# A change to a kernel

A Trainium2 kernel in raw Bass. Each change is traced through the code before it is run; then its result is given, and at the end why.

## The inputs

The reference program's inputs, by name, type and shape:

~~~text
x: float32 [1, 256, 256]
ctx_768: float32 [1, 4096, 192]
L0_xattn_Wq: float32 [256, 1024]
L0_xattn_Wk: float32 [192, 1024]
L0_xattn_Wv: float32 [192, 1024]
L0_xattn_Wo: float32 [1024, 256]
L0_xattn_bo: float32 [256]
L0_attn_w_attn: float32 [256, 288]
L0_attn_w_proj: float32 [256, 256]
L0_ffn_router_w: float32 [256, 8]
L0_ffn_router_b: float32 [8]
L0_ffn_routed_w1: float32 [8, 256, 128]
L0_ffn_routed_w3: float32 [8, 256, 128]
L0_ffn_routed_w2: float32 [8, 128, 256]
L0_ffn_shared_w1: float32 [2, 256, 128]
L0_ffn_shared_w3: float32 [2, 256, 128]
L0_ffn_shared_w2: float32 [2, 128, 256]
~~~

## The kernel

This version passes the check below. Parts that the changes do not touch are left out, as marked.

~~~python
from contextlib import ExitStack
import concourse.bass as bass
import numpy as np
from concourse import mybir
F32 = mybir.dt.float32
F16 = mybir.dt.float16
BF16 = mybir.dt.bfloat16
U32 = mybir.dt.uint32
ALU = mybir.AluOpType
ACT = mybir.ActivationFunctionType
AX_X = mybir.AxisListType.X
P = 128
N = 256
NQ = N // P
D = 256
DC = D // P
M = 4096
CD = 192
HEADS = 16
HD = 64
PAIRS = HEADS // 2
TILES = M // P
CHUNK = 512
CHUNKS = M // CHUNK
GROUP = 4
GROUPS = TILES // GROUP
RESTACK = 1024
RESTACKS = M // RESTACK
PROBS = 8
W_SCALE = 256.0
MAX_UNIT = 64.0
Q_SCALE = float(HD) ** -0.5
EPS = 1e-5
SHD = 16
SH8 = P // SHD
S_SCALE = float(SHD) ** -0.5
MASKED = -1e30
FILLS_0, FILLS = 4, 12
E = 8
ES = 2
EA = E + ES
H = 128
TE = NQ * EA
HEAD = 8
Q_STEP = 8
K_STEP = 9
MAX_STEP = 11
V_STEPS = (17, 19, 21, 23, 25, 29)
V_STEPS_FIRST = (17, 18, 19, 20, 22, 24, 27, 30)
M4_STEP = 27
ROWS_STEP = 29
MAXES = 2 * NQ * CHUNKS
IDENT_CONSTS, ZERO_CONSTS, QK_CONSTS, ALL_CONSTS = 6, 8, 10, 19
MAX_UNITS = float(np.array([MAX_UNIT] * 2, np.float16).view(np.float32)[0])
DVE_HI = (3, 5)
HI_LAG, LO_LAG = 2, 4
O_COLS = 2 * HD + 1
V_COLS = O_COLS + 1
P_SCALE = 64.0
POOL_K, POOL_V = 3, 7
COPIES = 4
A1, B1, A2, B2 = range(4)
def build(nc, x, ctx_main, ctx_tail, w_kv, w_q, w_o, bo, w_sq, w_sk, w_sv, w_proj, router_w,
          router_b, w1, w3, w2, out):
    with ExitStack() as stack:
        def sb(name, shape, dt):
            return stack.enter_context(nc.sbuf_tensor(name, shape, dt))
        def sem(name):
            return stack.enter_context(nc.semaphore(name))
# ... lines 70 to 111 left out
        head_rows = sb("head_rows", [P, SH8], F32)
# ... lines 113 to 119 left out
        sy = sb("sy", [P, NQ, D], F32)
        k_st_f32 = k_st[:, :, :].rearrange("p a m -> p (a m)").bitcast(F32)
        sp = k_st_f32[:, 0:12 * 512].rearrange("p (f n) -> p f n", n=512)
        sk_blocks = k_st_f32[:, 12 * 512:16 * 512].rearrange("p (h n) -> p h n", h=SH8)
        v_flat = v[:, :, :, :].rearrange("p t a n -> p (t a n)")
        yt = sb("yt", [P, DC, N], F32)
# ... lines 126 to 145 left out
        bank = [stack.enter_context(nc.psum_tensor(f"bank{i}", [P, 512], F32)) for i in range(8)]
        score_b = bank[0:2]
        out_b = (bank[2], bank[7])
        kv_b = bank[3:5]
        max_b = bank[5:7]
        x_loaded, bo_loaded, w_tail_loaded = sem("x_loaded"), sem("bo_loaded"), sem("w_tail_loaded")
        w2_loaded = sem("w2_loaded")
# ... lines 153 to 165 left out
        q_stacked = sem("q_stacked")
        scores_ready, probs_ready = sem("scores_ready"), sem("probs_ready")
        hi_ready, lo_ready = sem("hi_ready"), sem("lo_ready")
        lo_odd_ready = sem("lo_odd_ready")
        hi_weighed, lo_weighed = sem("hi_weighed"), sem("lo_weighed")
        out_taken, o_chain = sem("out_taken"), sem("o_chain")
        o_transposed, o_norm_t_ready = sem("o_transposed"), sem("o_norm_t_ready")
        copied = sem("copied")
        o_norm_ready, wo_ready, x_added = sem("o_norm_ready"), sem("wo_ready"), sem("x_added")
        var_ready, std_ready, xn_ready = sem("var_ready"), sem("std_ready"), sem("xn_ready")
        xt_psum, xt_ready = sem("xt_psum"), sem("xt_ready")
        sproj_ready, sproj_taken, sq_taken = sem("sproj_ready"), sem("sproj_taken"), sem("sq_taken")
        s_scores, s_neg, s_exp = sem("s_scores"), sem("s_neg"), sem("s_exp")
        s_pt, s_pt_hi, s_pt_lo, s_pv = sem("s_pt"), sem("s_pt_hi"), sem("s_pt_lo"), sem("s_pv")
        sy_ready, yt_psum, yt_ready, sproj_out = sem("sy_ready"), sem("yt_psum"), sem("yt_ready"), sem("sproj_out")
        var_tile_ready, inv_std_ready, xt3_psum, xt3_ready = sem("var_tile_ready"), sem("inv_std_ready"), sem("xt3_psum"), sem("xt3_ready")
        router_ready, gap_ready, gap_exp = sem("router_ready"), sem("gap_ready"), sem("gap_exp")
        h_ready, silu_ready, gated_ready = sem("h_ready"), sem("silu_ready"), sem("gated_ready")
        expert_out, expert_added = sem("expert_out"), sem("expert_added")
        dve_step = sem("dve_step")
        stored = sem("stored")
        block = stack.enter_context(nc.Block())
        def v_part(g, at):
            return v[:, GROUP * g:GROUP * (g + 1), :, at:at + HD].rearrange("p t a n -> p (t a) n")
        def kv_group(g):
            return kv_b[g % 2][:, :].rearrange("p (t n) -> p t n", n=HD)
        def raw_chunk(j):
            if j < 2:
                flat = probs[:, :, :].rearrange("p b n -> p (b n)")
            else:
                flat = v_f32
            at = (j % 2) * 2 * RESTACK
            return flat[:, at:at + RESTACK], flat[:, at + RESTACK:at + 2 * RESTACK]
        def wait_ctx_split(engine, j):
            engine.wait_ge(ctx_hi_ready, 2 * (j + 1))
            engine.wait_ge(ctx_lo_ready, min(j + 2, 4))
            if j > 0:
                engine.wait_ge(ctx_pool_lo, (1, 2, 4)[j - 1])
        def max_banks(former):
            return (*max_b,) if former else (*max_b, *score_b)
        def copy_buffer(m):
            return probs[:, PROBS - COPIES + m % COPIES, :]
        def wait_copy_used(engine, m):
            if m < CHUNKS - POOL_K:
                engine.wait_ge(k_lo_ready, POOL_K + m + 1)
            else:
                engine.wait_ge(v_lo_ready, POOL_K + m - CHUNKS + 1)
        def wait_lo(engine, p, t, last):
            if not last or t < HEAD:
                engine.wait_ge(lo_ready, p * TILES + t + 1)
            elif t % 2 == 0:
                engine.wait_ge(lo_ready, p * TILES + HEAD + (t - HEAD) // 2 + 1)
            else:
                engine.wait_ge(lo_odd_ready, (t - HEAD) // 2 + 1)
        def tokens(first, count):
            return slice(first, first + count)
        last_wo_b = (kv_b[0], out_b[0])
        def fill(f):
            if f < FILLS_0:
                return f // 2, 0, 4 * (f % 2), 4, P
            f -= FILLS_0
            return f // 4, 1, 2 * (f % 4), 2, 2 * P
        def gated(e):
            return ctx_hi[:, :].bitcast(F32)[:, (e % 16) * P:(e % 16 + 1) * P]
        def spt_of(f):
            if f < 8:
                both = v_flat[:, f * 1024:(f + 1) * 1024]
            else:
                both = (k_hi, k_lo)[(f - 8) // 2][:, ((f - 8) % 2) * 1024:((f - 8) % 2 + 1) * 1024]
            return both[:, 0:512], both[:, 512:1024]
        def repeated(ap, n):
            return ap.rearrange("p (a m) -> p a m", a=1).broadcast_to([ap.shape[0], n, ap.shape[1]])
        @block.sync
        def _(sp_q):
            sp_q.dma_start(x_in[:, :, :], x.rearrange("(h p) d -> p h d", p=P)).then_inc(x_loaded, 16)
            sp_q.dma_start(kv_raw[:, :], w_kv[0]).then_inc(kv_loaded, 16)
            def load_ctx(j):
                sl = tokens(RESTACK * j, RESTACK)
                main, tail = raw_chunk(j)
                sp_q.dma_start(main, ctx_main[:, sl]).then_inc(ctx_loaded[j], 16)
                sp_q.dma_start(tail[0:HD, :], ctx_tail[:, sl]).then_inc(ctx_loaded[j], 16)
                sp_q.dma_start(tail[HD:P, :], ctx_tail[:, sl]).then_inc(ctx_loaded[j], 16)
            load_ctx(0)
            sp_q.dma_start(q_raw[:, :, :], w_q[0]).then_inc(q_loaded, 16)
            load_ctx(1)
            sp_q.dma_start(bo_all[:, :], bo.rearrange("(a d) -> a d", a=1).broadcast_to([P, D])).then_inc(bo_loaded, 16)
            load_ctx(2)
            load_ctx(3)
# ... lines 254 to 257 left out
            def restack(g, parts, former_scores=None):
                sp_q.wait_ge(k_lo_ready, parts)
                sp_q.wait_ge(k_hi_ready, parts)
                if former_scores is not None:
                    sp_q.wait_ge(scores_ready, former_scores)
                sl = tokens(RESTACK * g, RESTACK)
                for rows, to, which, part in (
                    (slice(0, HD), slice(0, HD), A1, k_hi), (slice(0, HD), slice(0, HD), A2, k_hi),
                    (slice(HD, P), slice(HD, P), B1, k_hi), (slice(HD, P), slice(HD, P), B2, k_hi),
                    (slice(0, HD), slice(HD, P), A1, k_lo), (slice(HD, P), slice(0, HD), B1, k_lo),
                ):
                    sp_q.dma_start(k_st[to, which, sl], part[rows, sl]).then_inc(restacked[g], 16)
# ... lines 270 to 285 left out
                def now(value):
                    return sp_q.snap(sp_q.to_reg(value))
# ... lines 288 to 313 left out
            def const(ins):
                made[0] += 1
                ins.then_inc(consts, 1)
                pool.wait_ge(consts, made[0])
# ... lines 318 to 366 left out
            def step(p, t, first=False):
                pool.wait_ge(hi_ready, p * TILES + t + 1)
                if not first:
                    pool.wait_ge(lo_weighed, p * TILES + t + 1 - PROBS)
                pool.tensor_tensor(probs_lo[:, t % PROBS, :], probs[:, t % PROBS, :], probs_hi[:, t % PROBS, :],
                                   ALU.subtract).then_inc(lo_ready, 1)
# ... lines 373 to 381 left out
            def inverse_std(h, count):
                pool.wait_ge(var_tile_ready, count)
                pool.tensor_tensor(inv_std[:, h:h + 1], mean_var[:, h, 1:2], minus_half[:, :],
                                   ALU.pow).then_inc(inv_std_ready, 1)
# ... lines 386 to 392 left out
        def _(act):
# ... lines 394 to 397 left out
            def split_ctx(j):
                act.wait_ge(ctx_loaded[j], 48)
                sl = tokens(RESTACK * j, RESTACK)
                main, tail = raw_chunk(j)
                act.copy(ctx_hi[:, sl], main).then_inc(ctx_hi_ready, 1)
                act.copy(ctx_st[:, sl], tail).then_inc(ctx_hi_ready, 1)
            def step(p, t, first=False, last=False):
                act.wait_ge(scores_ready, p * TILES + t + 1)
                if not first:
                    wait_lo(act, p, t - PROBS, last)
                act.activation(probs[:, t % PROBS, :], score_b[t % 2][:, :], ACT.Exp).then_inc(probs_ready, 1)
                if last or (not first and t in DVE_HI):
                    return
                if not first:
                    act.wait_ge(hi_weighed, p * TILES + t + 1 - PROBS)
                    if t - 1 in DVE_HI:
                        act.wait_ge(hi_ready, p * TILES + t)
                act.activation(probs_hi[:, t % PROBS, :], score_b[t % 2][:, :], ACT.Exp).then_inc(hi_ready, 1)
            def copy(m, psum):
                if m == 0:
                    wait_ctx_split(act, 1)
                if m >= COPIES:
                    wait_copy_used(act, m - COPIES)
                act.activation(copy_buffer(m), psum[:, :], ACT.Copy, scale=1.0 / W_SCALE).then_inc(copied, 1)
            def prepare(n, t, former=True):
                if K_STEP <= t < K_STEP + CHUNKS:
                    c = t - K_STEP
                    act.wait_ge(kv_ready, n * (CHUNKS + GROUPS) + c + 1)
                    if former:
                        act.wait_ge(restacked[c // 2], n * 96)
# ... lines 428 to 433 left out
                if t in steps:
                    values(n, steps.index(t), former)
            def values(n, g, former=True):
                act.wait_ge(kv_ready, n * (CHUNKS + GROUPS) + CHUNKS + g + 1)
                if former:
                    act.wait_ge(lo_weighed, (n - 1) * TILES + GROUP * (g + 1))
                elif g == 0:
                    wait_ctx_split(act, RESTACKS - 1)
                act.activation(v_part(g, HD), kv_group(g), ACT.Copy, scale=1.0 / W_SCALE).then_inc(v_hi_ready, 1)
                if not former and g < POOL_V:
                    copy(CHUNKS - POOL_K + g, kv_b[g % 2])
# ... lines 445 to 454 left out
            with act.Fori(0, PAIRS - 1) as i:
                for t in range(HEAD, TILES):
                    step(i, t)
                    prepare(i + 1, t)
                values(i + 1, GROUPS - 2)
                for t in range(HEAD):
                    step(i + 1, t)
                    if t == 3:
                        values(i + 1, GROUPS - 1)
            for t in range(HEAD, TILES):
                step(PAIRS - 1, t, last=True)
            def take_queries(c, psum, made):
                act.wait_ge(sproj_ready, made)
                act.activation(sq[:, c, :], psum[:, 0:N], ACT.Copy, scale=S_SCALE).then_inc(sq_taken, 1)
            take_queries(0, kv_b[1], 2)
            for f in range(FILLS + 2):
                if f >= 2:
                    act.wait_ge(s_pt, f - 1)
                    act.copy(spt_of(f - 2)[0], bank[3 + f % 2][:, :]).then_inc(s_pt_hi, 1)
                if f < FILLS:
                    _, _, _, heads, keys = fill(f)
                    act.wait_ge(s_neg, f + 1)
                    for h in range(heads):
                        last = act.activation(sp[:, f, h * keys:(h + 1) * keys],
                                              bank[f % 3][:, h * keys:(h + 1) * keys], ACT.Exp,
                                              bias=sneg[:, f, h:h + 1])
                    last.then_inc(s_exp, 1)
                if f == 1:
                    take_queries(1, bank[5], 3)
            for s in range(TE):
                act.wait_ge(h_ready, s + 1)
                if s >= 2:
                    act.wait_ge(gated_ready, s - 1)
                act.activation(act_h[:, s % 2, :], bank[s % 3][:, 0:P], ACT.Silu).then_inc(silu_ready, 1)
        @block.vector
        def _(dve):
            chain = [0]
            def link(ins):
                chain[0] += 1
                ins.then_inc(dve_step, 1)
                dve.wait_ge(dve_step, chain[0])
            def split_weights(n, former=True):
                dve.wait_ge(kv_loaded, n * 16 + 16)
                if former:
                    dve.wait_ge(kv_ready, n * (CHUNKS + GROUPS))
                dve.tensor_scalar(kv_hi[:, :], kv_raw[:, :], W_SCALE, None, ALU.mult).then_inc(w_split, 1)
                dve.wait_ge(w_split, n * 2 + 1)
                dve.scalar_tensor_tensor(kv_lo[:, :], kv_raw[:, :], W_SCALE, kv_hi[:, :],
                                         ALU.mult, ALU.subtract).then_inc(w_split, 1)
            dve.wait_ge(x_loaded, 16)
            for h in range(NQ):
# ... lines 506 to 510 left out
            for h in range(NQ):
                dve.tensor_scalar(xn[:, h, :], x_in[:, h, :], mean_var[:, h, 0:1], inv_std[:, h:h + 1],
                                  ALU.subtract, ALU.mult).then_inc(xn_ready, 1)
            split_weights(0, False)
            dve.wait_ge(xt_psum, 1)
            dve.tensor_copy(xt[:, :, :].rearrange("p c n -> p (c n)"), out_b[0][:, :]).then_inc(xt_ready, 1)
            def split_ctx(j):
                sl = tokens(RESTACK * j, RESTACK)
                dve.wait_ge(ctx_loaded[j], 48)
                dve.wait_ge(ctx_hi_ready, 2 * j + 1)
                main, tail = raw_chunk(j)
                dve.tensor_tensor(ctx_lo[:, sl], main, ctx_hi[:, sl], ALU.subtract).then_inc(ctx_lo_ready, 1)
                if j == 0:
                    dve.wait_ge(ctx_hi_ready, 2)
                    dve.tensor_tensor(ctx_st[HD:P, sl], tail[HD:P, :], ctx_st[HD:P, sl],
                                      ALU.subtract).then_inc(ctx_lo_ready, 1)
            def split_queries(n, former=True):
                dve.wait_ge(q_ready, n + 1)
                if former:
                    dve.wait_ge(max_ready, n * MAXES)
                    dve.wait_ge(q_stacked, n * 6)
                dve.tensor_scalar(q_nat[:, 0, :], kv_b[1][:, 0:N], Q_SCALE, None, ALU.mult).then_inc(q_taken, 1)
                dve.wait_ge(q_taken, n * 2 + 1)
                dve.scalar_tensor_tensor(q_nat[:, 1, :], kv_b[1][:, 0:N], Q_SCALE, q_nat[:, 0, :],
                                         ALU.mult, ALU.subtract).then_inc(q_taken, 1)
            def prepare(n, t, former=True):
                if t == Q_STEP:
                    split_weights(n, former)
                    split_queries(n, former)
                def part_max(j):
                    dve.wait_ge(max_ready, n * MAXES + j + 1)
                    if former and j == 0:
                        dve.wait_ge(max4_ready, n)
                    dve.tensor_reduce(max_part[:, j % 4, j // 4:j // 4 + 1], max_banks(former)[j % len(max_banks(former))][:, :], AX_X,
                                      ALU.max).then_inc(max_taken, 1)
# ... lines 546 to 550 left out
                if K_STEP <= t < K_STEP + (CHUNKS if former else POOL_K):
# ... lines 552 to 556 left out
                    dve.scalar_tensor_tensor(k_lo[:, sl], kv_b[c % 2][:, :], 1.0 / W_SCALE, k_hi[:, sl],
                                             ALU.mult, ALU.subtract).then_inc(k_lo_ready, 1)
                if former and t - 1 in V_STEPS:
                    values(n, V_STEPS.index(t - 1))
                if maxes and former:
                    part_max(2 * (t - MAX_STEP) + 1)
                if t == M4_STEP:
# ... lines 564 to 569 left out
                    dve.tensor_scalar(neg_max[:, :], max4[:, :], -1.0 / MAX_UNIT, float(np.log(P_SCALE)) / MAX_UNIT,
                                      ALU.mult, ALU.add).then_inc(neg_max_ready, 1)
            def values(n, g):
                dve.wait_ge(v_hi_ready, n * GROUPS + g + 1)
                dve.scalar_tensor_tensor(v_part(g, 0), kv_group(g), 1.0 / W_SCALE, v_part(g, HD),
                                         ALU.mult, ALU.subtract).then_inc(v_lo_ready, 1)
            def stack_queries(n, former=True):
                if former:
                    dve.wait_ge(scores_ready, n * TILES)
                dve.wait_ge(q_taken, n * 2 + 2)
                dve.tensor_copy(q_st[0:HD, A1:B2 + 1:2, :], q_nat[0:HD, :, :]).then_inc(q_stacked, 1)
                dve.tensor_copy(q_st[HD:P, B1:B2 + 1:2, :], q_nat[HD:P, :, :]).then_inc(q_stacked, 1)
                dve.tensor_copy(q_st[HD:P, A1, :], q_nat[0:HD, 0, :]).then_inc(q_stacked, 1)
                dve.tensor_copy(q_st[0:HD, B1, :], q_nat[HD:P, 0, :]).then_inc(q_stacked, 1)
                dve.wait_ge(rows_ready, n + 1)
                dve.tensor_copy(q_st[HD:HD + 1, A2, :], max_b[0][HD:HD + 1, 0:N]).then_inc(q_stacked, 1)
                dve.tensor_copy(q_st[0:1, B2, :], max_b[0][0:1, 0:N]).then_inc(q_stacked, 1)
            def take_output(p):
                dve.wait_ge(lo_weighed, p * TILES + TILES)
                dve.wait_ge(x_added, p + 1)
                for a in range(2):
                    dve.tensor_copy(o_parts[:, a, :, :].rearrange("p h n -> p (h n)"),
                                    out_b[a][:, 0:NQ * O_COLS]).then_inc(out_taken, 1)
            def normalise(p):
                dve.wait_ge(out_taken, 2 * p)
                dve.reciprocal(inv_sum[:, :, :, :], o_parts[:, :, :, 2 * HD:2 * HD + 1]).then_inc(o_chain, 1)
                dve.tensor_tensor(o_both[:, :, :, :], o_parts[:, :, :, HD:2 * HD], o_parts[:, :, :, 0:HD],
                                  ALU.add).then_inc(o_chain, 1)
                dve.wait_ge(o_chain, 2 * p)
                dve.wait_ge(x_added, p)
                for a in range(2):
                    ins = dve.tensor_tensor(o_norm[:, :, a, :], o_both[:, a, :, :],
                                            inv_sum[:, a, :, :].broadcast_to([P, NQ, HD]), ALU.mult)
                ins.then_inc(o_norm_ready, 1)
            def take_transposed(p):
                dve.wait_ge(o_transposed, p)
                dve.tensor_copy(o_norm_t[:, :], kv_b[0][:, 0:N]).then_inc(o_norm_t_ready, 1)
            def add_output(p):
                dve.wait_ge(wo_ready, p)
                dve.wait_ge(x_added, p)
                dve.tensor_tensor(xs[:, :, :].rearrange("p h d -> p (h d)"), kv_b[1][:, :],
                                  xs[:, :, :].rearrange("p h d -> p (h d)"), ALU.add).then_inc(x_added, 1)
# ... lines 612 to 662 left out
            def add_and_measure(h, psum):
                link(dve.tensor_tensor(xs[:, h, :], psum[:, 0:D], xs[:, h, :], ALU.add))
                link(dve.bn_stats(stats[:, h, :], xs[:, h, :]))
                link(dve.bn_aggr(mean_var[:, h, :], stats[:, h, :]))
                dve.tensor_scalar(mean_var[:, h, 1:2], mean_var[:, h, 1:2], EPS, None,
                                  ALU.add).then_inc(var_tile_ready, 1)
            def normalise_tile(h, count):
                dve.wait_ge(inv_std_ready, count)
                dve.tensor_scalar(xn[:, h, :], xs[:, h, :], mean_var[:, h, 0:1], inv_std[:, h:h + 1],
                                  ALU.subtract, ALU.mult).then_inc(xn_ready, 1)
            def take_tile(to, h, psum, psum_ready, count, taken):
                dve.wait_ge(psum_ready, count)
                dve.tensor_copy(to[:, :, h * P:(h + 1) * P],
                                psum[:, 0:DC * P].rearrange("p (c n) -> p c n", c=DC)).then_inc(taken, 1)
            dve.wait_ge(x_added, PAIRS)
            for h in range(NQ):
                dve.wait_ge(wo_ready, PAIRS + h)
                add_and_measure(h, last_wo_b[h])
            for h in range(NQ):
                normalise_tile(h, h + 1)
            for h in range(NQ):
                take_tile(xt, h, bank[h], xt_psum, 2 + h, xt_ready)
            dve.wait_ge(sproj_ready, 1)
            dve.wait_ge(consts, ALL_CONSTS)
            dve.tensor_tensor(sk_blocks[:, :, :], repeated(max_b[0][:, 0:N], SH8),
                              head_rows[:, :].rearrange("p (h a) -> p h a", a=1).broadcast_to([P, SH8, N]),
                              ALU.mult).then_inc(sproj_taken, 1)
            dve.memset(sv_hi[:, :, SHD:SHD + 1], 1.0)
            dve.memset(sv_lo[:, :, SHD:SHD + 1], 0.0).then_inc(sproj_taken, 1)
            def take_values():
                dve.wait_ge(sproj_ready, 4)
                sv_psum = max_b[1][:, 0:NQ * SHD].rearrange("p (h n) -> p h n", h=NQ)
                link(dve.tensor_copy(sv_hi[:, :, 0:SHD], sv_psum))
                dve.tensor_tensor(sv_lo[:, :, 0:SHD], sv_psum, sv_hi[:, :, 0:SHD], ALU.subtract).then_inc(sproj_taken, 1)
            def negative_maxima(f):
                heads = fill(f)[3]
                dve.wait_ge(s_scores, f + 1)
                link(dve.tensor_reduce(smax[:, f, 0:heads], bank[f % 3][:, :].rearrange("p (h k) -> p h k", h=heads),
                                       AX_X, ALU.max))
                dve.tensor_scalar(sneg[:, f, 0:heads], smax[:, f, 0:heads], -1.0, float(np.log(P_SCALE)),
                                  ALU.mult, ALU.add).then_inc(s_neg, 1)
            def take_transposes(f):
                hi, lo = spt_of(f)
                dve.wait_ge(s_pt_hi, f + 1)
                dve.tensor_tensor(lo, bank[3 + f % 2][:, :], hi, ALU.subtract).then_inc(s_pt_lo, 1)
            def head_outputs(h):
                dve.wait_ge(s_pv, (FILLS_0, FILLS)[h])
                o = bank[6 + h][:, 0:HEADS * (SHD + 1)].rearrange("p (g n) -> p g n", n=SHD + 1)
                link(dve.reciprocal(sinv[:, h, :], o[:, :, SHD]))
                dve.tensor_tensor(sy[:, h, :].rearrange("p (g n) -> p g n", n=SHD), o[:, :, 0:SHD],
                                  sinv[:, h, :].rearrange("p (g a) -> p g a", a=1).broadcast_to([P, HEADS, SHD]),
                                  ALU.mult).then_inc(sy_ready, 1)
            def top_two(h):
                dve.wait_ge(router_ready, h + 1)
                link(dve.tensor_tensor(logits[:, h, :], bank[6][:, 0:E], router_b_sb[:, :], ALU.add))
                link(dve.max(top8[:, h, :], logits[:, h, :]))
                link(dve.max_index(top_at[:, h, :], top8[:, h, :], logits[:, h, :]))
                dve.tensor_copy(top_no[:, h, :], top_at[:, h, 0:2])
                dve.tensor_tensor(gap[:, h:h + 1], top8[:, h, 1:2], top8[:, h, 0:1], ALU.subtract).then_inc(gap_ready, 1)
            def gate_values(h):
                dve.wait_ge(gap_exp, h + 1)
                link(dve.tensor_scalar(e_gap1[:, h:h + 1], e_gap[:, h:h + 1], 1.0, None, ALU.add))
                link(dve.reciprocal(gate12[:, h, 0:1], e_gap1[:, h:h + 1]))
                link(dve.tensor_tensor(gate12[:, h, 1:2], gate12[:, h, 0:1], e_gap[:, h:h + 1], ALU.mult))
            def spread_gates(h):
                for k, to in enumerate((first_gate, second_gate)):
                    ins = dve.tensor_scalar(to[:, h, :], expert_no[:, :], top_no[:, h, k:k + 1], gate12[:, h, k:k + 1],
                                            ALU.is_equal, ALU.mult)
                link(ins)
                link(dve.tensor_tensor(gates[:, h, :], first_gate[:, h, :], second_gate[:, h, :], ALU.add))
            for f in range(FILLS + 2):
# ... lines 734 to 738 left out
                    take_transposes(f - 2)
                if f == FILLS_0 + 3:
                    head_outputs(0)
                if f == FILLS_0 + 4:
                    take_tile(yt, 0, bank[5], yt_psum, 1, yt_ready)
                if f == FILLS_0 + 5:
                    dve.wait_ge(sproj_out, 1)
                    add_and_measure(0, bank[5])
                if f == FILLS_0 + 6:
                    normalise_tile(0, NQ + 1)
                if f == FILLS_0 + 7:
                    take_tile(xt, 0, bank[5], xt3_psum, 1, xt3_ready)
            head_outputs(1)
            def gate_up(s):
                dve.wait_ge(silu_ready, s + 1)
                dve.tensor_tensor(gated(s), bank[s % 3][:, P:2 * P], act_h[:, s % 2, :], ALU.mult).then_inc(gated_ready, 1)
            def add_expert(s):
                h, e = s // EA, s % EA
                dve.wait_ge(expert_out, s + 1)
                o = bank[3 + s % 2][:, 0:D]
                if e < E:
                    ins = dve.scalar_tensor_tensor(xs[:, h, :], o, gates[:, h, e:e + 1], xs[:, h, :], ALU.mult, ALU.add)
                else:
                    ins = dve.tensor_tensor(xs[:, h, :], o, xs[:, h, :], ALU.add)
                ins.then_inc(expert_added, 1)
                dve.wait_ge(expert_added, s + 1)
            gate_up(0)
            top_two(0)
            gate_up(1)
            take_tile(yt, 1, bank[5], yt_psum, 2, yt_ready)
            gate_values(0)
            gate_up(2)
            spread_gates(0)
            for s in range(TE):
                add_expert(s)
                if s + 3 < TE:
                    gate_up(s + 3)
                if s == 0:
                    dve.wait_ge(sproj_out, 2)
                    add_and_measure(1, bank[5])
                if s == 1:
                    normalise_tile(1, NQ + 2)
                if s == 2:
                    take_tile(xt, 1, bank[5], xt3_psum, 2, xt3_ready)
                if s == 4:
                    top_two(1)
                if s == 5:
                    gate_values(1)
                if s == 6:
                    spread_gates(1)
        @block.tensor
        def _(pe):
            def transposes(to, src, ready, count, done):
                pe.wait_ge(ready, count)
                for c in range(DC):
                    for h in range(NQ):
                        ins = pe.transpose(to[:, c * N + h * P:c * N + (h + 1) * P], src[:, h, c * P:(c + 1) * P], ident[:, :])
                ins.then_inc(done, 1)
            def keep_warm(products, psum):
                for _ in range(products):
                    pe.matmul(psum[:, 0:P], ident_h[:, :], ident_h[:, :], start=True, stop=True)
# ... lines 800 to 803 left out
            def wait_values(groups, pairs=0):
                pe.wait_ge(v_hi_ready, pairs * GROUPS + groups)
                pe.wait_ge(v_lo_ready, pairs * GROUPS + groups)
            def queries(n, former=True):
                pe.wait_ge(q_loaded, n * 16 + 16)
                if former:
                    pe.wait_ge(x_added, n)
                    wait_values(0, n)
                else:
                    pe.wait_ge(xt_ready, 1)
                for c in range(DC):
                    ins = pe.matmul(kv_b[1][:, 0:N], q_raw[:, c, :], xt[:, c, :], start=(c == 0), stop=(c == DC - 1))
                ins.then_inc(q_ready, 1)
            def five(main, tail):
                return ((kv_hi, main, ctx_hi), (kv_hi, main, ctx_lo), (kv_lo, main, ctx_hi),
                        (kv_hi, tail, ctx_st), (kv_lo, tail, ctx_st))
            def keys(n, c, former=True):
# ... lines 821 to 833 left out
                ins.then_inc(kv_ready, 1)
            def values(n, g, former=True):
                if not former:
                    pe.wait_ge(copied, CHUNKS - POOL_K + g - 1)
                elif g < 2:
                    pe.wait_ge(k_lo_ready, n * CHUNKS + CHUNKS - 1 + g)
                else:
                    wait_values(g - 1, n)
                for j in range(GROUP):
                    for s, (w, at, data) in enumerate(five(2 * P, 3 * P)):
                        ins = pe.matmul(kv_b[g % 2][:, j * P:(j + 1) * P], data[:, tokens(P * (GROUP * g + j), P)],
                                        w[:, at:at + P], start=(s == 0), stop=(s == 4))
                ins.then_inc(kv_ready, 1)
            def max_scores(n, j, former=True):
                h, a, c = j % 2, (j // 2) % 2, j // 4
                if a == 0 and h == 0:
                    pe.wait_ge(k_hi_ready, n * CHUNKS + c + 1)
                if j == 0:
                    pe.wait_ge(q_taken, n * 2 + 1)
                banks = len(max_banks(former))
                if j >= banks or former:
                    pe.wait_ge(max_taken, n * MAXES + j - banks + 1)
                r = slice(HD * a, HD * a + HD)
                pe.matmul(max_banks(former)[j % banks][:, :], q_nat[r, 0, h * P:(h + 1) * P], k_hi[r, tokens(CHUNK * c, CHUNK)],
                          start=True, stop=True).then_inc(max_ready, 1)
            def max_rows(n):
                pe.wait_ge(neg_max_ready, n + 1)
                pe.wait_ge(q_taken, n * 2 + 2)
                for a, row in ((0, HD), (1, 0)):
                    for h in range(NQ):
                        ins = pe.matmul(max_b[0][row:row + 1, h * P:(h + 1) * P], neg_max[:, a * 2 + h:a * 2 + h + 1],
                                        ident_h[:, :], start=True, stop=True)
                ins.then_inc(rows_ready, 1)
# ... lines 867 to 886 left out
            def scores(p, t, first=False, last=False):
                if not first or t >= 2:
                    pe.wait_ge(probs_ready if last and t - 2 >= HEAD else hi_ready, p * TILES + t - 1)
                if t % 8 == 0:
                    pe.wait_ge(restacked[t // 8], p * 96 + 96)
                if t == 0:
                    pe.wait_ge(q_stacked, p * 6 + 6)
                sl = tokens(P * t, P)
                for k, (one, two) in enumerate(((A1, A2), (B1, B2))):
                    o = score_b[t % 2][:, k * N:(k + 1) * N]
                    pe.matmul(o, k_st[:, one, sl], q_st[:, one, :], start=True, stop=False)
                    ins = pe.matmul(o, k_st[:, two, sl], q_st[:, two, :], start=False, stop=True)
                ins.then_inc(scores_ready, 1)
            def weigh_hi(p, t, first=False):
                pe.wait_ge(hi_ready, p * TILES + t + 1)
                if t % GROUP == 0:
                    wait_values(t // GROUP + 1, p)
                for a in range(2):
                    if t == 0 and not first:
                        pe.wait_ge(out_taken, 2 * p - 1 + a)
                    for h in range(NQ):
                        at = a * N + h * P
                        ins = pe.matmul(out_b[a][:, h * O_COLS:(h + 1) * O_COLS], probs_hi[:, t % PROBS, at:at + P],
                                        v[:, t, a, 0:O_COLS], start=(t == 0 and h == 0), stop=False)
                ins.then_inc(hi_weighed, 1)
            def weigh_lo(p, t, last=False):
                wait_lo(pe, p, t, last)
                for a in range(2):
                    for h in range(NQ):
                        at = a * N + h * P
                        ins = pe.matmul(out_b[a][:, h * O_COLS + HD:(h + 1) * O_COLS],
                                        probs_lo[:, t % PROBS, at:at + P], v[:, t, a, HD:O_COLS],
                                        start=False, stop=(t == TILES - 1 and h == NQ - 1))
                ins.then_inc(lo_weighed, 1)
            def transpose_output(p, last_values):
                pe.wait_ge(o_norm_ready, p)
                wait_values(-1, last_values)
                for h in range(NQ):
                    ins = pe.transpose(kv_b[0][:, h * P:(h + 1) * P], o_norm[:, h, :, :].rearrange("p a n -> p (a n)"),
                                       ident[:, :])
                ins.then_inc(o_transposed, 1)
            def project_output(p, last_values):
                pe.wait_ge(o_norm_t_ready, p)
                wait_values(0, last_values)
                pe.wait_ge(o_loaded, p * 16)
                for h in range(NQ):
                    ins = pe.matmul(kv_b[1][:, h * D:(h + 1) * D], o_norm_t[:, h * P:(h + 1) * P], o_raw[:, :],
                                    start=True, stop=True)
                ins.then_inc(wo_ready, 1)
# ... lines 936 to 947 left out
            def weigh(p, t, last=False):
                weigh_hi(p, t - HI_LAG)
                weigh_lo(p, t - LO_LAG, last)
            with pe.Fori(0, PAIRS - 1) as i:
                for t in range(HEAD, TILES):
                    scores(i, t)
                    prepare(i + 1, t, lambda: weigh(i, t))
                values(i + 1, GROUPS - 2)
                weigh_hi(i, TILES - 2)
                weigh_lo(i, TILES - 4)
                weigh_lo(i, TILES - 3)
                for t in range(HEAD):
                    scores(i + 1, t)
                    if t == 0:
                        values(i + 1, GROUPS - 1)
                        weigh_hi(i, TILES - 1)
                        weigh_lo(i, TILES - 2)
                    if t == 1:
                        weigh_lo(i, TILES - 1)
                    if t == 4:
                        transpose_output(i + 1, i + 2)
                    if t == 6:
                        project_output(i + 1, i + 2)
                    if t >= HI_LAG:
                        weigh_hi(i + 1, t - HI_LAG)
                    if t >= LO_LAG:
                        weigh_lo(i + 1, t - LO_LAG)
            for t in range(HEAD, TILES):
                scores(PAIRS - 1, t, last=True)
                weigh(PAIRS - 1, t, True)
            weigh_hi(PAIRS - 1, TILES - 2)
            weigh_hi(PAIRS - 1, TILES - 1)
            for t in range(TILES - LO_LAG, TILES):
                weigh_lo(PAIRS - 1, t, True)
            keep_warm(34, max_b[1])
            transpose_output(PAIRS, PAIRS)
            keep_warm(12, max_b[1])
            pe.wait_ge(o_norm_t_ready, PAIRS)
            pe.wait_ge(o_loaded, PAIRS * 16)
            for h in range(NQ):
                pe.matmul(last_wo_b[h][:, 0:D], o_norm_t[:, h * P:(h + 1) * P], o_raw[:, :],
                          start=True, stop=True).then_inc(wo_ready, 1)
            def tile_transposes(psum, src, h, ready, count, done):
                pe.wait_ge(ready, count)
                for c in range(DC):
                    ins = pe.transpose(psum[:, c * P:(c + 1) * P], src[:, h, c * P:(c + 1) * P], ident[:, :])
                ins.then_inc(done, 1)
            keep_warm(36, max_b[1])
            for h in range(NQ):
                tile_transposes(bank[h], xn, h, xn_ready, 3 + h, xt_psum)
            keep_warm(10, max_b[1])
            pe.wait_ge(xt_ready, 3)
            pe.wait_ge(w_tail_loaded, 16 * 8)
            pe.wait_ge(consts, ALL_CONSTS)
            for c in range(DC):
                ins = pe.matmul(max_b[0][:, 0:N], w_sk_sb[:, c, :], xt[:, c, :], start=(c == 0), stop=(c == DC - 1))
            ins.then_inc(sproj_ready, 1)
            def self_queries(f, psum):
                for c in range(DC):
                    ins = pe.matmul(psum[:, 0:N], w_sq_sb[:, c, f * P:(f + 1) * P], xt[:, c, :],
                                    start=(c == 0), stop=(c == DC - 1))
                ins.then_inc(sproj_ready, 1)
            def self_values():
                for h in range(NQ):
                    for c in range(DC):
                        ins = pe.matmul(max_b[1][:, h * SHD:(h + 1) * SHD], xt[:, c, h * P:(h + 1) * P],
                                        w_sv_sb[:, c, :], start=(c == 0), stop=(c == DC - 1))
                ins.then_inc(sproj_ready, 1)
            self_queries(0, kv_b[1])
            def self_scores(f):
                c, tile, h0, heads, nk = fill(f)
                pe.wait_ge(sproj_taken, 1)
                pe.wait_ge(sq_taken, c + 1)
                if f >= 3:
                    pe.wait_ge(s_exp, f - 2)
                pe.matmul(bank[f % 3][:, :], sq[:, c, tile * P:(tile + 1) * P], sk_blocks[:, h0:h0 + heads, 0:nk],
                          start=True, stop=False)
                diagonal = bank[f % 3][:, :].rearrange("p (h k) -> p h k", h=heads)[:, :, nk - P:nk]
                pe.matmul(diagonal, ident_b[:, :], diag4[:, 0:heads, :], start=False, stop=True).then_inc(s_scores, 1)
            def self_transposes(f):
                pe.wait_ge(s_exp, f + 1)
                if f >= 2:
                    pe.wait_ge(s_pt_lo, f - 1)
                for b in range(4):
                    ins = pe.transpose(bank[3 + f % 2][:, b * P:(b + 1) * P], sp[:, f, b * P:(b + 1) * P], ident[:, :])
                ins.then_inc(s_pt, 1)
            def self_weigh(f):
                c, tile, h0, heads, nk = fill(f)
                hi, lo = spt_of(f)
                pe.wait_ge(s_pt_lo, f + 1)
                pe.wait_ge(sproj_taken, 3)
                for h in range(heads):
                    at = (SH8 * c + h0 + h) * (SHD + 1)
                    o = bank[6 + tile][:, at:at + SHD + 1]
                    products = [(part, k, values_part) for k in range(nk // P)
                                for part, values_part in ((hi, sv_hi), (hi, sv_lo), (lo, sv_hi))]
                    for m, (part, k, values_part) in enumerate(products):
                        b = h * (nk // P) + k
                        ins = pe.matmul(o, part[:, b * P:(b + 1) * P], values_part[:, k, :],
                                        start=(m == 0), stop=(m == len(products) - 1))
                ins.then_inc(s_pv, 1)
            def self_project(h):
                pe.wait_ge(yt_ready, h + 1)
                for c in range(DC):
                    ins = pe.matmul(bank[5][:, 0:D], yt[:, c, h * P:(h + 1) * P], w_proj_sb[:, c, :],
                                    start=(c == 0), stop=(c == DC - 1))
                ins.then_inc(sproj_out, 1)
            def route(h):
                pe.wait_ge(xt3_ready, h + 1)
                if h == 1:
                    pe.wait_ge(gap_ready, 1)
                for c in range(DC):
                    ins = pe.matmul(bank[6][:, 0:E], xt[:, c, h * P:(h + 1) * P], router_w_sb[:, c, :],
                                    start=(c == 0), stop=(c == DC - 1))
                ins.then_inc(router_ready, 1)
            def expert_up(s):
                h, e = s // EA, s % EA
                if s < 3:
                    pe.wait_ge(s_exp, FILLS - 2 + s)
                else:
                    pe.wait_ge(gated_ready, s - 2)
                if e == 0:
                    pe.wait_ge(xt3_ready, h + 1)
                for k, w in enumerate((w1_sb, w3_sb)):
                    for c in range(DC):
                        ins = pe.matmul(bank[s % 3][:, k * P:(k + 1) * P], w[:, e, c, :], xt[:, c, h * P:(h + 1) * P],
                                        start=(c == 0), stop=(c == DC - 1))
                ins.then_inc(h_ready, 1)
            def expert_down(s):
                pe.wait_ge(gated_ready, s + 1)
                if s >= 2:
                    pe.wait_ge(expert_added, s - 1)
                pe.matmul(bank[3 + s % 2][:, 0:D], gated(s), w2_sb[:, s % EA, :],
                          start=True, stop=True).then_inc(expert_out, 1)
            for f in range(FILLS + 3):
                if f < FILLS:
                    self_scores(f)
                if f == 1:
                    self_queries(1, bank[5])
                    self_values()
                if 1 <= f <= FILLS:
                    self_transposes(f - 1)
                if f >= 3:
                    self_weigh(f - 3)
                if f == FILLS_0 + 4:
                    tile_transposes(bank[5], sy, 0, sy_ready, 1, yt_psum)
                if f == FILLS_0 + 5:
                    self_project(0)
                if f == FILLS_0 + 7:
                    tile_transposes(bank[5], xn, 0, xn_ready, 5, xt3_psum)
                if f == FILLS:
                    pe.wait_ge(w2_loaded, 16)
                    route(0)
                if f >= FILLS:
                    expert_up(f - FILLS)
            tile_transposes(bank[5], sy, 1, sy_ready, 2, yt_psum)
            for s in range(TE):
                expert_down(s)
                if s + 3 < TE:
                    expert_up(s + 3)
                if s == 0:
                    self_project(1)
                if s == 2:
                    tile_transposes(bank[5], xn, 1, xn_ready, 6, xt3_psum)
                if s == 4:
                    route(1)
def kernel(**inputs):
    import concourse.bacc as _bacc
    from concourse import mybir as _mybir
    from concourse.bass_utils import run_bass_kernel_spmd as _run
    a = {k: np.asarray(v) for k, v in inputs.items()}
    def by_pair(w):
        w = w.reshape(w.shape[0], PAIRS, P).transpose(1, 0, 2)
        return np.concatenate([w, w[-1:]], axis=0)
    wk, wv = by_pair(a["L0_xattn_Wk"]), by_pair(a["L0_xattn_Wv"])
    w_attn = a["L0_attn_w_attn"]
    arrays = {
        "x": a["x"][0],
        "ctx_main": a["ctx_768"][0].T[0:P],
        "ctx_tail": a["ctx_768"][0].T[P:CD],
        "w_kv": np.concatenate([part for w in (wk, wv) for part in (w[:, 0:P], np.concatenate([w[:, P:CD]] * 2, axis=1))], axis=2),
        "w_q": by_pair(a["L0_xattn_Wq"]).reshape(PAIRS + 1, DC, P, P).transpose(0, 2, 1, 3),
        "w_o": a["L0_xattn_Wo"].reshape(PAIRS, P, D),
        "bo": a["L0_xattn_bo"],
        "w_sq": w_attn[:, 0:D],
        "w_sk": np.concatenate([w_attn[:, D:D + SHD]] * SH8, axis=1),
        "w_sv": w_attn[:, D + SHD:D + 2 * SHD],
        "w_proj": a["L0_attn_w_proj"],
        "router_w": a["L0_ffn_router_w"],
        "router_b": a["L0_ffn_router_b"],
        "w1": np.concatenate([a["L0_ffn_routed_w1"], a["L0_ffn_shared_w1"]], axis=0),
        "w3": np.concatenate([a["L0_ffn_routed_w3"], a["L0_ffn_shared_w3"]], axis=0),
        "w2": np.concatenate([a["L0_ffn_routed_w2"], a["L0_ffn_shared_w2"]], axis=0),
    }
    arrays = {f"in_{k}": np.ascontiguousarray(v) for k, v in arrays.items()}
    nc = _bacc.Bacc("TRN2", target_bir_lowering=False, num_devices=1)
    args = [nc.dram_tensor(k, v.shape, _mybir.dt.from_np(v.dtype), kind="ExternalInput").ap() for k, v in arrays.items()]
    out = nc.dram_tensor("out", (N, D), F32, kind="ExternalOutput").ap()
    build(nc, *args, out)
    r = _run(nc, [arrays], core_ids=[0])
    return r.results[0]["out"].reshape(1, N, D)
~~~

## The check

Each version is built for the chip and then run in the instruction-level simulator with its race detector on. The run must end, and the outputs must be finite and agree with the reference within bounds. A version can fail by a data race, a semaphore race, a deadlock, NaN or inf, wrong values, a read of memory that it has not written, or a refusal by the build. The simulator fills memory that was never written with NaN and refuses most reads of bytes that still belong to an earlier tile. The race detector takes semaphore waits and drains, with what follows from them, as order. Queue order serves between TensorE's matmuls and transposes, except in the row-tile case below; on another engine it does not order a compute instruction's write after an earlier compute instruction's read, whatever the distance. It also counts as data races, when nothing orders them, two engines on one PSUM bank and 32-partition quadrant, reads included; two matmuls from different row tiles of one tiling mode into one bank and quadrant; and two Pool instructions in which different Q7 cores both read or both write the same 16 partitions, the cores being counted from each operand's start partition. A wait on an engine's compute instruction covers its earlier compute instructions. Most reads of SBUF or PSUM bytes last written under another tensor's name are refused, padding included.

## Change 1, to the kernel above

~~~diff
--- before.py
+++ after.py
@@ -175,6 +175,7 @@
         var_ready, std_ready, xn_ready = sem("var_ready"), sem("std_ready"), sem("xn_ready")
         xt_psum, xt_ready = sem("xt_psum"), sem("xt_ready")
         sproj_ready, sproj_taken, sq_taken = sem("sproj_ready"), sem("sproj_taken"), sem("sq_taken")
+        sk_ready = sem("sk_ready")
         s_scores, s_neg, s_exp = sem("s_scores"), sem("s_neg"), sem("s_exp")
         s_pt, s_pt_hi, s_pt_lo, s_pv = sem("s_pt"), sem("s_pt_hi"), sem("s_pt_lo"), sem("s_pv")
         sy_ready, yt_psum, yt_ready, sproj_out = sem("sy_ready"), sem("yt_psum"), sem("yt_ready"), sem("sproj_out")
@@ -684,9 +685,10 @@
                 take_tile(xt, h, bank[h], xt_psum, 2 + h, xt_ready)
             dve.wait_ge(sproj_ready, 1)
             dve.wait_ge(consts, ALL_CONSTS)
-            dve.tensor_tensor(sk_blocks[:, :, :], repeated(max_b[0][:, 0:N], SH8),
-                              head_rows[:, :].rearrange("p (h a) -> p h a", a=1).broadcast_to([P, SH8, N]),
-                              ALU.mult).then_inc(sproj_taken, 1)
+            for h0, h1, k0, k1 in ((0, SH8 // 2, 0, P), (SH8 // 2, SH8, 0, P), (0, SH8, P, N)):
+                dve.tensor_tensor(sk_blocks[:, h0:h1, k0:k1], repeated(max_b[0][:, k0:k1], h1 - h0),
+                                  head_rows[:, h0:h1].rearrange("p (h a) -> p h a", a=1).broadcast_to([P, h1 - h0, k1 - k0]),
+                                  ALU.mult).then_inc(sk_ready, 1)
             dve.memset(sv_hi[:, :, SHD:SHD + 1], 1.0)
             dve.memset(sv_lo[:, :, SHD:SHD + 1], 0.0).then_inc(sproj_taken, 1)
             def take_values():
@@ -748,7 +750,6 @@
                     normalise_tile(0, NQ + 1)
                 if f == FILLS_0 + 7:
                     take_tile(xt, 0, bank[5], xt3_psum, 1, xt3_ready)
-            head_outputs(1)
             def gate_up(s):
                 dve.wait_ge(silu_ready, s + 1)
                 dve.tensor_tensor(gated(s), bank[s % 3][:, P:2 * P], act_h[:, s % 2, :], ALU.mult).then_inc(gated_ready, 1)
@@ -763,9 +764,9 @@
                 ins.then_inc(expert_added, 1)
                 dve.wait_ge(expert_added, s + 1)
             gate_up(0)
+            head_outputs(1)
             top_two(0)
             gate_up(1)
-            take_tile(yt, 1, bank[5], yt_psum, 2, yt_ready)
             gate_values(0)
             gate_up(2)
             spread_gates(0)
@@ -774,17 +775,19 @@
                 if s + 3 < TE:
                     gate_up(s + 3)
                 if s == 0:
+                    take_tile(yt, 1, bank[5], yt_psum, 2, yt_ready)
+                if s == 1:
                     dve.wait_ge(sproj_out, 2)
                     add_and_measure(1, bank[5])
-                if s == 1:
+                if s == 2:
                     normalise_tile(1, NQ + 2)
-                if s == 2:
+                if s == 3:
                     take_tile(xt, 1, bank[5], xt3_psum, 2, xt3_ready)
-                if s == 4:
+                if s == 5:
                     top_two(1)
-                if s == 5:
+                if s == 6:
                     gate_values(1)
-                if s == 6:
+                if s == 7:
                     spread_gates(1)
         @block.tensor
         def _(pe):
@@ -959,10 +962,10 @@
                 for t in range(HEAD):
                     scores(i + 1, t)
                     if t == 0:
-                        values(i + 1, GROUPS - 1)
                         weigh_hi(i, TILES - 1)
                         weigh_lo(i, TILES - 2)
                     if t == 1:
+                        values(i + 1, GROUPS - 1)
                         weigh_lo(i, TILES - 1)
                     if t == 4:
                         transpose_output(i + 1, i + 2)
@@ -1016,7 +1019,7 @@
             self_queries(0, kv_b[1])
             def self_scores(f):
                 c, tile, h0, heads, nk = fill(f)
-                pe.wait_ge(sproj_taken, 1)
+                pe.wait_ge(sk_ready, min(f + 1, 2) if tile == 0 else 3)
                 pe.wait_ge(sq_taken, c + 1)
                 if f >= 3:
                     pe.wait_ge(s_exp, f - 2)
@@ -1035,7 +1038,7 @@
                 c, tile, h0, heads, nk = fill(f)
                 hi, lo = spt_of(f)
                 pe.wait_ge(s_pt_lo, f + 1)
-                pe.wait_ge(sproj_taken, 3)
+                pe.wait_ge(sproj_taken, 2)
                 for h in range(heads):
                     at = (SH8 * c + h0 + h) * (SHD + 1)
                     o = bank[6 + tile][:, at:at + SHD + 1]
@@ -1100,16 +1103,17 @@
                     route(0)
                 if f >= FILLS:
                     expert_up(f - FILLS)
-            tile_transposes(bank[5], sy, 1, sy_ready, 2, yt_psum)
             for s in range(TE):
                 expert_down(s)
                 if s + 3 < TE:
                     expert_up(s + 3)
                 if s == 0:
+                    tile_transposes(bank[5], sy, 1, sy_ready, 2, yt_psum)
+                if s == 1:
                     self_project(1)
-                if s == 2:
+                if s == 3:
                     tile_transposes(bank[5], xn, 1, xn_ready, 6, xt3_psum)
-                if s == 4:
+                if s == 5:
                     route(1)
 def kernel(**inputs):
     import concourse.bacc as _bacc
~~~

### Trace

1. The diff, hunk by hunk.
   - A new semaphore `sk_ready` is declared.
   - DVE: the single `sk_blocks` product becomes three products over (heads 0-3, keys 0-127), (heads 4-7, keys 0-127) and (heads 0-7, keys 128-255). They read `max_b[0]`, write `sk_blocks`, and increment `sk_ready` instead of `sproj_taken`.
   - DVE: `head_outputs(1)` moves behind `gate_up(0)` (bank 7, `sy`, `sy_ready`).
   - DVE: `take_tile(yt, 1, ...)` moves to s == 0, and the following tile-1 stages move one s later (bank 5, bank 6, `xn`, `xt`, `gates`).
   - PE: in the pair loop `values(i + 1, GROUPS - 1)` moves from t == 0 to t == 1 (`kv_b[1]`, `kv_ready`).
   - PE: `self_scores` waits on `sk_ready` for 1, 2 or 3; `self_weigh` waits for `sproj_taken` 2 instead of 3.
   - PE: the tile-1 `sy` transposes move to s == 0, and its projection, transposes and routing move one s later.

2. The pieces against their readers. `fill(0)` gives (0, 0, 0, 4, 128): heads 0-3, keys 0-127, wait 1, the first product. `fill(1)` gives h0 = 4, wait 2, the second product. `fill(2)` and `fill(3)` reuse these heads with c = 1 and wait 2. `fill(4)` gives tile 1, heads 0-1, 256 keys, wait 3; `fill(11)` gives heads 6-7, wait 3. Each matmul's `sk_blocks[:, h0:h0 + heads, 0:nk]` is therefore written before it is read, under the same alias. Each product has one PSUM input (`max_b[0]`) and one SBUF input (`head_rows`), and the ranges of output and inputs agree: 4×128, 4×128, 8×128.

3. The `sproj_taken` count. The visible increments are now the `sv_lo` memset (1) and `take_values` (2). `pe.wait_ge(sproj_taken, 2)` in `self_weigh` thus covers both value parts, ones column included. This count closes.

4. What else hung on the old `pe.wait_ge(sproj_taken, 1)`? It stood in `self_scores(0)` and meant that the whole DVE read of `max_b[0]` was over. `max_b = bank[5:7]`, so `max_b[0]` is `bank[5]`. PE writes that bank again at f == 1: `self_queries(1, bank[5])`, whose matmuls write `psum[:, 0:N]`, columns 0-255.

   PE by hand:
   - the sk projection into bank 5, `sproj_ready` 1;
   - `self_queries(0, kv_b[1])`, `sproj_ready` 2;
   - f = 0: `self_scores(0)`, waits `sk_ready` 1 and `sq_taken` 1;
   - f = 1: `self_scores(1)`, waits `sk_ready` 2 and `sq_taken` 1;
   - then at once `self_queries(1, bank[5])`, which holds no wait of its own.

   DVE by hand: after `sproj_ready` 1, product one (`sk_ready` 1), product two (2), and product three reading `max_b[0][:, 128:256]` (3). At the moment PE passes `sk_ready` 2, product three may still be pending or reading.

5. Does another wait order product three before that write? `sq_taken` 1 comes from ACT's `take_queries(0, kv_b[1], 2)`, which waits only for `sproj_ready` 2 from PE. It carries nothing from DVE's third product. `self_scores(1)` has no `s_exp` wait because `f >= 3` is false. `self_transposes(0)`, which waits `s_exp` 1 and so would reach DVE's `negative_maxima(0)` behind product three, is issued only after `self_queries(1, bank[5])` in the same trip. A wait for 2 covers product two and the DVE instructions before it, not one after it. The first `sk_ready` 3 wait is at f = 4. No printed edge orders the read.

6. The consequence in memory: DVE reads bank 5, columns 128-255, all four quadrants, while TensorE may write columns 0-255 of the same bank and quadrants. The Trainium skill's PSUM page states that a TensorE write and a VectorE read of one bank and quadrant at once is a collision that hardware does not arbitrate. Even with a late third product, the columns overlap, so keys 128-255 could be taken from the c = 1 queries. This is an unordered write after read on the same bytes.

7. `self_values` follows, into `max_b[1]`, bank 6. Its DVE reader, `take_values`, waits for `sproj_ready` 4; the last users there before it are PE's `keep_warm` products, in PE order. No second conflict appears there.

8. The moved `values(i + 1, 7)`. It writes `kv_b[1]` after `wait_values(6, n)`, so groups 0-5, including group 5 in that bank, have been read. ACT takes it at t == 3 after `kv_ready` n·16 + 16, PE issues it at t == 1, and ACT's `lo_weighed` (n−1)·32 + 32 is met by `weigh_lo(i, 31)` on that same trip. `transpose_output` at t == 4 waits for v_hi/v_lo up to 8n + 7, and `project_output` at t == 6 for all eight, before bank 4 is rewritten. Scores for t up to 3 do not depend on group 7. The DVE part is partly left out (lines 612 to 662); the printed lines show no cycle.

9. The tail. `gate_up(0)` ahead of `head_outputs(1)` needs silu 1, hence `expert_up(0)` at f = 12, which needs `s_exp` 10 and `xt3_ready` 1, not `sy`. PE then reaches `expert_down(0)` with `gated_ready` 1; its bank 3 was last read by `take_transposes(10)`, covered by `s_pt_lo` 12 in `self_weigh(11)`. At s = 0 the transposes wait `sy_ready` 2, already ahead in DVE's order; `take_tile(yt, 1)` follows on DVE at s = 0, `self_project(1)` on PE at s = 1, `add_and_measure` on DVE at s = 1, `normalise_tile` at s = 2, PE transposes and DVE take at s = 3. `route(1)` at s = 5 meets `top_two(1)` at s = 5. `expert_up(10)` is issued at s = 7, after `xt3_ready` 2. `spread_gates(1)` at s = 7 precedes `add_expert(10)`. `gap_ready` and `var_tile_ready` keep their relative order, so this part closes without a cycle.

10. Weighing. The sole fault is at bank 5 between the third product and `self_queries(1, bank[5])`. The missing edge holds on every schedule, and a detector working from waits would meet it before any output could be compared. The reordered tail and the pair loop show no competing fault. The forecast is a data race on PSUM bank 5.

Verdict before the run: it fails with a data race (chance of passing: 4 in 100).

### Result

The version failed with a data race.

~~~text
PsumBankConflict: PSUM bank conflict (core 0): PE WRITE(bank5) and the earlier DVE READ(bank5) both use PSUM bank 5, partitions 0-31, and nothing orders them: the earlier instruction is DVE instruction #611 and engine PE is only synchronized with DVE instructions through #610.
Prior Instruction I-1841 : DVE TensorTensor out=[dt.float32@k_st_set+6272:[[8192, 128], [256, 8], [1, 128]]] in=[dt.float32@bank5_set+128:[[512, 128], [0, 8], [1, 128]], dt.float32@head_rows_set:[[8, 128], [1, 8], [0, 128]]] op=AluOpType.mult  update:S[sk_ready]++1
Current Instruction I-4124 :  PE Matmult out=[dt.float32@bank5_set:[[512, 128], [1, 256]]] in=[dt.float32@xt_set:[[512, 128], [1, 256]], dt.float32@w_sq_sb_set+128:[[512, 128], [1, 128]]] start_tensor_calc=True stop_tensor_calc=False tile_size=(128, 128) tile_position=(0, 0) 
~~~

## Trying a fix

Steps 4 to 6 found this fault. DVE #611, `max_b[0]` from column 128, is the third product; #610, PE's last synchronized DVE instruction, is the second, whose `sk_ready` 2 PE awaited. I-4124 starts `self_queries(1, bank[5])`. The repair makes that write wait for `sk_ready` 3.

~~~diff
--- before.py
+++ after.py
@@ -1087,4 +1087,5 @@
                     self_scores(f)
                 if f == 1:
+                    pe.wait_ge(sk_ready, 3)
                     self_queries(1, bank[5])
                     self_values()
~~~

A count of 3 covers every DVE read of bank 5 before PE rewrites it, while the first four fills keep their early waits of 1 and 2. The third product needs only `sproj_ready` 1 and the constants, and no DVE wait stands between the products, so no cycle arises. The moved tail keeps its counts. The remaining risk is a fault in the moved `values(i + 1, GROUPS - 1)`, whose DVE partner is partly left out. Chance of passing: 92 in 100.

The patched version passed the check.

The pass confirms that the added wait closes the bank 5 race and that no second fault showed; the patched version was not run on a chip. The patch cures the fault. The first four fills keep their waits of 1 and 2 in the code, but fills 2 and 3 now follow the wait for 3, so only fills 0 and 1 can precede the third product. Its overlap with `self_values` is given up too.

## Why change 1 failed

Two engines on one PSUM bank and quadrant must be ordered, by the check and the Trainium skill's PSUM page. Before the change `pe.wait_ge(sproj_taken, 1)` followed the single product, so it guarded the bank as well as the data. By that page, if the two accesses overlap in time, a chip raises a collision error and the read may return wrong data; the overlapping columns could also be overwritten before they are read.

The trace in hindsight. The forecast of the trace was right, and by the reported cause: steps 4 to 6 hold, and they decide the case.

Step 8 left the omitted DVE lines open. The patched version keeps the moved `values`, the `sproj_taken` count of 2 and the shifted tail, and it passes, so the doubt of step 8 is settled for the simulator and steps 3 and 9 are borne out there, though no run tested those hunks alone.

To carry over. When one instruction that reads a PSUM bank is split and its consumers wait for only some of the pieces, check the next access, read or write, to the same bank and quadrant by another engine against the last piece; the old wait may have protected the bank as well as the data.
